# A change to a kernel

A Trainium2 kernel in raw Bass. Each change is traced through the code before it is run; then its result is given, and at the end why.

## The inputs

From the reference program:

~~~python
kernel_name = 'mk_rec_standalone_d1_rec_r8_0d7084'
~~~

The reference program's inputs, by name, type and shape:

~~~text
r_conts: float32 [2048, 13]
r_cates: int32 [2048, 26]
L0_rec_combs: float32 [2048, 741]
L0_rec_emb_table: float32 [12500, 64]
L0_rec_W1: float32 [3237, 1024]
L0_rec_b1: float32 [1024]
L0_rec_ln1_g: float32 [1024]
L0_rec_ln1_b: float32 [1024]
L0_rec_W2: float32 [1024, 1024]
L0_rec_b2: float32 [1024]
L0_rec_ln2_g: float32 [1024]
L0_rec_ln2_b: float32 [1024]
L0_rec_Wout: float32 [1024, 1]
L0_rec_bout: float32 [1]
~~~

## The kernel

This version passes the check below. Parts that the changes do not touch are left out, as marked.

~~~python
from contextlib import ExitStack
import numpy as np
import concourse.bass as bass
from concourse import mybir
F32 = mybir.dt.float32
F32R = mybir.dt.float32r
I32 = mybir.dt.int32
U32 = mybir.dt.uint32
ALU = mybir.AluOpType
ACT = mybir.ActivationFunctionType
P = 128
BATCH = 2048
TILES = BATCH // P
CONT = 13
CATE = 26
FIELDS = CONT + CATE
DIM = 64
VOCAB = 12500
HID = 1024
HALF = HID // 2
EPS = 1e-5
PAIR_ROW0 = FIELDS * DIM
EK = CATE * DIM // P
CC = CONT * CATE
NN = CONT * (CONT - 1) // 2
CONT_AT = CC + NN
FT = 3
PART = CONT_AT + CONT + 1 - FT * P
PART_PAD = 59
PACKED = FT * P + PART_PAD
V_AT = CONT_AT - FT * P
CATE_PAIRS = CATE * (CATE - 1) // 2
NF = 6
FK = 1
KT = EK + NF
K2 = HID // P
W2_AT = 4
W2_EARLY = 3
Y_PART = 2
Y_PARTS = K2 // Y_PART
GROUPS = ((0, 4), (4, 7), (7, 10), (10, 13))
NG = len(GROUPS)
SAMPLES = 4
QUAD = 32
E_ROWS = QUAD - CATE
E_LOW = CONT - E_ROWS
E_COLS = CONT + E_LOW
E_SLOTS = E_COLS // SAMPLES
MOVE = CATE + E_SLOTS
WIDE = MOVE * SAMPLES
STEPS = P // SAMPLES // 2
FILLS = 4
PER_FILL = STEPS // FILLS
V_TILES = (CONT + 1) // 2
V_FIRST = (V_TILES - 1, 0, 1, 2)
V_BEHIND = {9: 3, 10: 4, 11: 5}
TABLE_BEHIND = 6
V_LAST = 5
IN_FLIGHT = 4
PAIR_BREAKS = (4, 8, 13, 18)
COPIES = 4
COPY_ROWS = VOCAB // COPIES
COPY_RUN = 25
STEADY = (0, "own 1", 1, 2, 3, "factor prev", 4, "own 2", "late prev", 13, 14, "own 3", 15, 16, 17, 18, 5,
          "gram 0", 6, "gram 1", 7, "gram 2", 8, "gram 3", 9, 10, "next 0", 11, 12)
FIRST = (0, 1, 2, 3, "own 1", 4, 5, 6, "v 3", "own 2", "v 4", 7, 8, "v 5", "own 3", 9, 10, "gram 0", "gram 1", 11,
         "gram 2", "gram 3", "next 0", 12)
SECOND = (0, 1, 2, 3, "factor prev", "own 1", 13, 14, 4, "late prev", 15, 5, 6, "own 2", 16, 17, 18, 7, "own 3", 8, 9,
          "gram 0", "gram 1", 10, "gram 2", "gram 3", 11, "next 0", 12)
LAST = (0, "own 1", 1, 2, 3, "factor prev", 4, "own 2", "late prev", 13, 14, 15, "own 3", 16, 17, 18, 5,
        "gram 0", "gram 1", 6, "gram 2", 7, "gram 3", 8, 9, 10, 11, "factor", 12)
EMB_WAIT = {a: g + 1 for g, (a, b) in enumerate(GROUPS)}
def cont_at(i):
    return i * (FIELDS - 1) - i * (i - 1) // 2
def cate_at(f):
    return f * (CATE - 1) - f * (f - 1) // 2
def nn_at(i):
    return i * (CONT - 1) - i * (i - 1) // 2
def feature_tiles():
    cate0 = PAIR_ROW0 + CONT_AT
    return [(s, PAIR_ROW0 + P * s) for s in range(FT)] + [(FT + 1, cate0), (FT + 2, cate0 + P)]
def mixed_tile():
    left = CATE_PAIRS - 2 * P
    even, row = left // 16 * 16, PAIR_ROW0 + CONT_AT + 2 * P
    return [(0, CONT_AT - FT * P, PAIR_ROW0 + FT * P), (PART_PAD, even, row),
            (PART_PAD + even, left - even, row + even), (PART, PART_PAD - PART, PAIR_ROW0)]
def feature_rows():
    return np.arange(VOCAB, VOCAB + P, dtype=np.int32).reshape(P, FK)
def build(nc, conts, cates, emb, W1, b1, g1, be1, W2, b2, g2, be2, Wout, bout, rows, out):
    table = nc.dram_tensor("table_scratch", (VOCAB + P, DIM), F32, kind="Internal").ap()
    h1_dram = nc.dram_tensor("h1_scratch", (P, TILES, HID), F32, kind="Internal").ap()
    with ExitStack() as memory:
        def sb(name, shape, dt=F32, ctx=memory):
            return ctx.enter_context(nc.sbuf_tensor(name, shape, dt))
        def sem(name):
            return memory.enter_context(nc.semaphore(name))
        raw = ExitStack()
        raw_hi = [sb(f"raw_hi{k}", [P, HID], F32, raw) for k in range(KT)]
        raw_lo = [sb(f"raw_lo{k}", [P, HID], F32, raw) for k in range(KT)]
        spare = sb("spare", [P, 2 * STEPS * P], F32, raw)
        cc_dots, cc_rows = [sb(name, [P, NF * P], F32, raw)[:, 0:E_COLS * QUAD].rearrange("p (e b) -> p e b", b=QUAD)
                            for name in ("cc_dots", "cc_rows")]
        raw.close()
        w1_hi = sb("w1_hi", [P, KT, HID], F32R)
        w1_lo = sb("w1_lo", [P, KT, HID], F32R)
        g_still = sb("g_still", [P, P, QUAD], F32R)
        f_slots = sb("f_slots", [P, 2, NF, P], F32R)
        g_move = sb("g_move", [P, MOVE, P], F32R)
        x_hl = sb("x_hl", [P, 2, EK, P], F32R)
        xb = sb("xb", [P, CATE * DIM])
        dots = sb("dots", [P, CATE, QUAD])
        chosen = dots[:, :, :].rearrange("p g b -> p (g b)")[:, 0:CATE_PAIRS]
        parts = dots[:, EK:CATE, :].rearrange("p g b -> p (g b)")
        vbd = parts[:, 0:V_TILES * CONT].rearrange("p (n i) -> p n i", i=CONT)
        e_cols = parts[:, 128:128 + E_COLS]
        e_low = parts[:, 160:160 + 4 * SAMPLES]
        feats = sb("feats", [P, PACKED])
        h1_row = sb("h1_row", [P, HID])
        pairs = h1_row[:, 0:CATE * QUAD].rearrange("p (g b) -> p g b", b=QUAD)
        conts_sb = sb("conts_sb", [P, TILES * CONT])
        c1 = sb("c1", [P, CONT])
        idx_all = sb("idx_all", [P, TILES * CATE], U32)
        idx = idx_all[:, 0:2 * CATE].rearrange("p (x f) -> p x f", x=2)
        rows_sb = sb("rows_sb", [P, FK], I32)
        limit = sb("limit", [P, FK])
        last_row = sb("last_row", [P, DIM])
        last_col = sb("last_col", [DIM, 1])
        ee_bc = sb("ee_bc", [P, NN])
        ident = sb("ident", [P, P])
        small = sb("small", [P, 4 * 4])
        bn = small[:, 0:12].rearrange("p (h s) -> p h s", h=2)
        mv = small[:, 12:14]
        bout_bc = small[:, 14:15]
        st = sb("st", [P, 8])
        logit, prob = conts_sb[:, 0:TILES], conts_sb[:, TILES:2 * TILES]
        g1_col = sb("g1_col", [P, K2])
        be1_col = sb("be1_col", [P, K2])
        spare_at = [0]
        def lent(n):
            spare_at[0] += n
            return spare[:, spare_at[0] - n:spare_at[0]]
        cates_sb = lent(TILES * CATE).bitcast(I32)
        cates_f = lent(TILES * CATE)
        shift = lent(TILES * CATE)
        eT = lent(CONT)
        ee = lent(NN)[0:DIM, :]
        ones = lent(P)[0:DIM, :]
        e13 = lent(2 * DIM)[0:CONT, :].rearrange("p (a d) -> p a d", a=2)
        y_hi = w1_hi[:, 0:2, :].rearrange("p a (k b) -> p a k b", k=K2)
        y_lo = w1_lo[:, 0:2, :].rearrange("p a (k b) -> p a k b", k=K2)
        h1 = raw_hi[2:4]
        y = raw_lo[2][:, :].rearrange("p (k b) -> p k b", k=K2)
        h2 = raw_lo[3][:, :]
        w2_hi, w2_lo = w1_hi[:, W2_AT:W2_AT + K2, :], w1_lo[:, W2_AT:W2_AT + K2, :]
        n2 = raw_lo[12:14]
        a2 = raw_lo[14:16]
        r2 = raw_lo[16][:, :]
        b2_bc, g2_bc, be2_bc, wout_bc = [raw_hi[k][:, :] for k in range(12, 16)]
        def pb(name):
            return memory.enter_context(nc.psum_tensor(name, [P, 2, HALF], F32))
        acc = [pb("acc0"), pb("acc1")]
        tr = pb("tr")
        gr = pb("gr")
        cates_in = sem("cates_in")
        conts_in = sem("conts_in")
        e13_in = sem("e13_in")
        rows_in = sem("rows_in")
        last_col_in = sem("last_col_in")
        last_spread = sem("last_spread")
        last_row_done = sem("last_row_done")
        filled = sem("filled")
        table_in = [sem(f"table_in{n}") for n in range(COPIES)]
        last_rows_in = sem("last_rows_in")
        idx_step = sem("idx_step")
        idx_done = sem("idx_done")
        ident_ready = sem("ident_ready")
        w1_in = [sem(f"w1_in{k}") for k in range(KT)]
        v_rows_in = [sem(f"v_rows_in{n}") for n in range(V_TILES)]
        b1_in = sem("b1_in")
        v_in = sem("v_in")
        w1_rounded = sem("w1_rounded")
        w1_split = sem("w1_split")
        v_done = sem("v_done")
        eT_ready = sem("eT_ready")
        setup = sem("setup")
        vbd_ready = sem("vbd_ready")
        ee_ready = sem("ee_ready")
        s_ready = sem("s_ready")
        setup_done = sem("setup_done")
        gathered = [sem(f"gathered{g}") for g in range(NG)]
        trans_ready = sem("trans_ready")
        ts_hi = sem("ts_hi")
        ts_lo = sem("ts_lo")
        conts_done = sem("conts_done")
        cc_turned = sem("cc_turned")
        cc_whole = sem("cc_whole")
        feat_done = sem("feat_done")
        f_trans = sem("f_trans")
        f_hi = sem("f_hi")
        f_lo = sem("f_lo")
        gram_ready = sem("gram_ready")
        xg_hi = sem("xg_hi")
        xg_lo = sem("xg_lo")
# ... lines 204 to 241 left out
        LN_STEPS = 8
        def at(x):
            return slice(x, x + 1) if isinstance(x, int) else bass.ds(x, 1)
        block = memory.enter_context(nc.Block())
        def stands_alone(eng):
            eng.sem_inc(passed, 1)
        def last_psum():
            return gr[:, 0, 0:DIM]
        def t_bank(g):
            return (tr[:, 0, :], gr[:, 1, :])[g % 2]
        def gram_part(q, s):
            banks = (gr, tr)[q % 2][QUAD * s:QUAD * (s + 1), :, 0:PER_FILL * WIDE]
            return banks.rearrange("p u (c g s) -> p s u c g", c=PER_FILL, s=SAMPLES)[:, s, :, :, 0:CATE]
        def cc_part(q, half):
            at = slice(half * P // 2, (half + 1) * P // 2)
            banks = (gr, tr)[q % 2][at, :, 0:PER_FILL * WIDE].rearrange("p u (c w) -> p u c w", c=PER_FILL)
            to = cc_dots[at, :, :].rearrange("p e (u j) -> p u j e", u=2)
            return to[:, :, PER_FILL * q:PER_FILL * (q + 1), :], banks[:, :, :, SAMPLES * CATE:WIDE]
        def dots_part(q, s):
            to = dots[QUAD * s:QUAD * (s + 1), :, :].rearrange("p g (u j) -> p u j g", u=2)
            return to[:, :, PER_FILL * q:PER_FILL * (q + 1), :]
        def still_to(h, a, b, of):
            return g_still[DIM * h:DIM * (h + 1), :, of + 2 * a:2 * b:2].rearrange("p (j s) f -> p s j f", s=SAMPLES)
        def still_from(a, b, of):
            return x_hl[DIM * of:DIM * (of + 1), 0, a:b, :].rearrange("p k (s j) -> p s j k", s=SAMPLES)
        def still_psum(g, of):
            a, b = GROUPS[g]
            bank = t_bank(g)[DIM * of:DIM * (of + 1), 0:(b - a) * P]
            return bank.rearrange("p (k s j) -> p s j k", k=b - a, s=SAMPLES)
        def move_part(n, of, to):
            a, b = GROUPS[n]
            return (g_move[DIM * to:DIM * (to + 1), of + 2 * a:2 * b:2, :],
                    x_hl[DIM * of:DIM * (of + 1), 0, a:b, :])
        def late_view(h):
            return f_slots[:, h, FT:NF, :].rearrange("p k b -> p (k b)")
        def late_psum():
            return gr[:, 0, 0:3 * P]
        def factor_view(h):
            return f_slots[:, h, 0:FT, :].rearrange("p k b -> p (k b)")
        def factor_psum():
            return tr[:, 1, 0:FT * P]
        def tail_view(h):
            return f_slots[0:PART_PAD, h, FT, :]
        def tail_psum():
            return gr[0:PART_PAD, 0, 3 * P:4 * P]
        def sums2(par):
            return acc[par]
        def load_h1(eng, x, par):
            if not isinstance(x, int) or x >= 2:
                eng.wait_ge(t2_ready, x - 1)
                stands_alone(eng)
            eng.dma_start(h1[par][:, :], h1_dram[:, at(x), :].rearrange("p o n -> p (o n)")).then_inc(h1_in[par], 16)
        def v_rows(n):
            m = min(P, CONT * DIM - n * P)
            return raw_hi[EK + n][0:m, :] if n < NF else h1_row[0:m, :]
        @block.sync
        def _(sp):
            with nc.allow_non_contiguous_dma(reason="a row to the partitions"):
                sp.dma_start(last_col[:, :], emb[VOCAB - 1:VOCAB, :].rearrange("o d -> d o")).then_inc(last_col_in, 16)
            sp.dma_start(e13[:, 0, :], emb[0:CONT, :]).then_inc(e13_in, 16)
            def v_load(n):
                return v_rows(n), W1[n * P:n * P + v_rows(n).shape[0], :], v_rows_in[n]
            def table_copy(n):
                part = slice(n * COPY_ROWS, (n + 1) * COPY_ROWS)
                runs = [t[part, :].rearrange("(a r) d -> a (r d)", r=COPY_RUN) for t in (table, emb)]
                return runs[0], runs[1], table_in[n]
            loads = [v_load(n) for n in V_FIRST]
# ... lines 309 to 317 left out
            for n, (to, of, landed) in enumerate(loads):
# ... lines 319 to 322 left out
                if n == 2 * IN_FLIGHT:
                    sp.wait_ge(last_row_done, 1)
                    sp.dma_start(table[VOCAB:VOCAB + P, :], last_row[:, :]).then_inc(last_rows_in, 16)
                if n >= IN_FLIGHT:
                    sp.wait_ge(loads[n - IN_FLIGHT][2], 16)
# ... lines 328 to 358 left out
            sp.wait_ge(out_done, 16)
        @block.gpsimd
        def _(pool):
            nc.gpsimd.memset(ident[:, :], 0.0).then_inc(ident_ready, 1)
            pool.wait_ge(ident_ready, 1)
            nc.gpsimd.affine_select(out=ident[:, :], in_=ident[:, :], compare_op=ALU.not_equal, fill=1.0,
                                    base=0, pattern=[[-1, P]], channel_multiplier=1).then_inc(ident_ready, 1)
            def progress(x, f):
                if f == 7:
                    pool.wait_ge(f_trans, x - 1)
                    stands_alone(pool)
                elif f == 10:
                    pool.wait_ge(l_trans, x - 1)
                    stands_alone(pool)
                elif f == 14:
                    pool.wait_ge(trans_ready, NG * x)
                    stands_alone(pool)
                elif f in (21, 23, 25):
                    pool.wait_ge(gram_ready, FILLS * (x - 1) + (f - 19) // 2)
                    stands_alone(pool)
            def table_whole():
                for n in range(COPIES):
                    pool.wait_ge(table_in[n], 16)
                pool.wait_ge(last_rows_in, 16)
            def gather(x, par, first=False, tied=False):
                pool.wait_ge(idx_done, x + 1)
                stands_alone(pool)
                for g, (a, b) in enumerate(GROUPS):
                    bounded = first and g < NG - 1
                    if bounded:
                        pool.wait_ge(filled, g + 1)
                    elif first:
                        pool.wait_ge(idx_done, 2)
                        table_whole()
                    else:
                        pool.wait_ge(trans_ready, NG * (x - 1) + g + 1)
                        stands_alone(pool)
                    for f in range(2 * a, 2 * b):
                        if tied:
                            progress(x, f)
                        to = xb[:, f * DIM:(f + 1) * DIM]
                        at_row = bass.IndirectOffsetOnAxis(ap=idx[:, par, f:f + 1], axis=0)
                        if bounded:
                            done = nc.gpsimd.indirect_dma_start(out=to, out_offset=None, in_=emb, in_offset=at_row,
                                                                bounds_check=VOCAB - 1, oob_is_err=False)
                        else:
                            done = nc.gpsimd.indirect_dma_start(out=to, out_offset=None, in_=table, in_offset=at_row)
                        done.then_inc(gathered[g], 16)
            gather(0, 0, first=True)
            gather(1, 1)
            with pool.Fori(0, (TILES - 2) // 2) as i:
                for u in range(2):
                    gather(2 * i + (2 + u), u, tied=True)
            def affine2(x, par):
                pool.wait_ge(n2_ready, x + 1)
                if not isinstance(x, int) or x >= 2:
                    pool.wait_ge(logit_done, x - 1)
                nc.gpsimd.tensor_tensor(a2[par][:, :], n2[par][:, :], g2_bc, ALU.mult).then_inc(a2_mul, 1)
                pool.wait_ge(a2_mul, x + 1)
                nc.gpsimd.tensor_tensor(a2[par][:, :], a2[par][:, :], be2_bc, ALU.add).then_inc(a2_ready, 1)
            pool.wait_ge(par_in, 16 * 4)
            for x in range(2):
                affine2(x, x)
            with pool.Fori(0, (TILES - 4) // 2) as i:
                for u in range(2):
                    affine2(2 * i + (2 + u), u)
        @block.tensor
        def _(pe):
            def three(o, a, b, w, v, first, last):
                nc.tensor.matmul(o, a, w, start=first, stop=False)
                nc.tensor.matmul(o, a, v, start=False, stop=False)
                return nc.tensor.matmul(o, b, w, start=False, stop=last)
            def stationary(h, kt):
                return x_hl[:, h, kt, :] if kt < EK else f_slots[:, h, kt - EK, :]
            def half_k_tile(par, kt, h):
                return three(acc[par][:, h, :], stationary(0, kt), stationary(1, kt),
                             w1_hi[:, kt, h * HALF:(h + 1) * HALF],
                             w1_lo[:, kt, h * HALF:(h + 1) * HALF], kt == 0, kt == KT - 1)
            def transpose_group(x, g, first=False):
                a, b = GROUPS[g]
                n = 16 * 2 * (b - a)
                pe.wait_ge(gathered[g], n * x + n)
                if g >= 2:
                    pe.wait_ge(xg_lo, NG * x + g - 1)
                elif not first:
                    all_taken(x - 1)
                for kt in range(a, b):
                    last = nc.tensor.transpose(t_bank(g)[:, (kt - a) * P:(kt - a + 1) * P],
                                               xb[:, kt * P:(kt + 1) * P], ident[:, :])
                last.then_inc(trans_ready, 1)
            def all_taken(x):
                pe.wait_ge(taken_act, FILLS * x + FILLS)
                pe.wait_ge(taken_dve, FILLS * x + FILLS)
            def factor(x):
                pe.wait_ge(feat_done, x + 1)
                all_taken(x)
                for t in range(FT):
                    last = nc.tensor.transpose(tr[:, 1, t * P:(t + 1) * P], feats[:, t * P:(t + 1) * P], ident[:, :])
                last.then_inc(f_trans, 1)
            def late(x):
                pe.wait_ge(chosen_done, x + 1)
                for n, a in enumerate((CATE_PAIRS - P, 0, P)):
                    nc.tensor.transpose(gr[:, 0, n * P:(n + 1) * P], chosen[:, a:a + P], ident[:, :])
                nc.tensor.transpose(gr[0:PART_PAD, 0, 3 * P:4 * P], feats[:, FT * P:PACKED],
                                    ident[:, :]).then_inc(l_trans, 1)
            def gram(x, q, first=False):
                if q >= 2:
                    pe.wait_ge(taken_act, FILLS * x + q - 1)
                    pe.wait_ge(taken_dve, FILLS * x + q - 1)
                elif q == 1:
                    if not first:
# ... lines 470 to 490 left out
            def v_product(n):
                pe.wait_ge(v_rows_in[n], 16)
                rows_n = v_rows(n)
                for h in range(2):
                    done = nc.tensor.matmul(acc[1][0:CONT, h, :], vbd[0:rows_n.shape[0], n, :],
                                            rows_n[:, h * HALF:(h + 1) * HALF],
                                            start=n == V_FIRST[0], stop=n == V_LAST)
                if n == V_LAST:
                    done.then_inc(v_done, 1)
            v_product(V_FIRST[0])
            pe.wait_ge(ee_ready, 1)
            nc.tensor.matmul(tr[:, 1, 0:NN], ones, ee, start=True, stop=True).then_inc(s_ready, 1)
            for n in V_FIRST[1:]:
                v_product(n)
            pe.wait_ge(setup_done, 1)
            transpose_group(0, 0, first=True)
            def share(x, what, first, last):
                if what == "own 1":
                    transpose_group(x, 1, first)
                elif what == "own 2":
                    transpose_group(x, 2)
                elif what == "own 3":
                    transpose_group(x, 3)
                elif what in ("v 3", "v 4", "v 5"):
                    v_product(int(what[-1]))
                elif what in ("gram 0", "gram 1", "gram 2", "gram 3"):
                    gram(x, int(what[-1]), first)
                elif what == "factor":
                    factor(x)
                elif what == "next 0" and not last:
                    transpose_group(x + 1, 0)
                elif what == "factor prev":
                    factor(x - 1)
                elif what == "late prev":
                    late(x - 1)
            def k_tile(x, par, kt):
                if kt in EMB_WAIT:
                    pe.wait_ge(ts_lo, NG * x + EMB_WAIT[kt])
                if kt == EK:
                    pe.wait_ge(f_lo, x + 1)
                if kt == EK + FT:
                    pe.wait_ge(tail_lo, x + 1)
                for h in range(2):
                    done = half_k_tile(par, kt, h)
                if kt == KT - 1:
                    done.then_inc(acc_ready, 1)
                return done
            def iteration(x, par, order=STEADY, first=False, last=False):
                if not isinstance(x, int) or x >= 2:
                    pe.wait_ge(norm_act, x - 1)
                    pe.wait_ge(norm_dve, x - 1)
                elif x == 1:
                    pe.wait_ge(v_in, 1)
                for what in order:
                    if isinstance(what, str):
                        share(x, what, first, last)
                    elif what < EK:
                        if first:
                            pe.wait_ge(w1_split, what + 1)
                        done = k_tile(x, par, what)
                        if last:
                            done.then_inc(w1_free, 1)
                    else:
                        if isinstance(x, int) and x == 1:
                            pe.wait_ge(w1_split, what + 1)
                        k_tile(x - 1, 1 - par, what)
                if last:
                    for kt in range(EK, KT):
                        if kt == EK + 2:
                            late(x)
                            transpose2(0, 0)
                        done = k_tile(x, par, kt)
                        if kt < KT - 1:
                            done.then_inc(w1_free, 1)
                    product2(0, 0, first=True)
            def transpose2(x, par):
                t = tr if par == 0 else gr
                if isinstance(x, int) and x < 2:
                    pe.wait_ge(*((f_lo, TILES), (tail_lo, TILES))[par])
                pe.wait_ge(h1_in[par], 8 * x + 16 - 8 * par)
                if not isinstance(x, int) or x >= 2:
                    pe.wait_ge(y_ready, K2 * (x - 1))
                for k in range(K2):
                    last = nc.tensor.transpose(t[:, k // 4, (k % 4) * P:(k % 4 + 1) * P],
                                               h1[par][:, k * P:(k + 1) * P], ident[:, :])
                last.then_inc(t2_ready, 1)
# ... lines 577 to 606 left out
            iteration(0, 0, FIRST, first=True)
            iteration(1, 1, SECOND)
            iteration(2, 0)
            with pe.Fori(0, (TILES - 4) // 2) as i:
# ... lines 611 to 622 left out
        def _(act):
            def h1_store(x):
                act.wait_ge(norm_act, x + 1)
                act.wait_ge(norm_dve, x + 1)
                stands_alone(act)
                act.dma_start(h1_dram[:, at(x), :].rearrange("p o n -> p (o n)"), h1_row[:, :]).then_inc(h1_out, 16)
            act.dma_start(cates_sb, cates.rearrange("(p x) f -> p (x f)", x=TILES)).then_inc(cates_in, 16)
            act.dma_start(e13[:, 1, :], emb[0:CONT, :]).then_inc(e13_in, 16)
            def split_group(x, g):
                a, b = GROUPS[g]
                n = (b - a) * P
                act.wait_ge(trans_ready, NG * x + g + 1)
                nc.scalar.copy(x_hl[:, 0, a:b, :].rearrange("p k b -> p (k b)"), t_bank(g)[:, 0:n]).then_inc(ts_hi, 1)
            def still_copies(x, n):
                a, b = GROUPS[n]
                act.wait_ge(ts_hi, NG * x + n + 1)
                for of in range(2):
                    nc.scalar.copy(still_to(0, a, b, of), still_from(a, b, of))
            def move_copies(x, n, which=(0, 1, 2, 3)):
                for m in which:
                    to, x_hi = move_part(n, m // 2, m % 2)
                    last = nc.scalar.mul(to, x_hi, 2.0) if m % 2 else nc.scalar.copy(to, x_hi)
                if which[-1] == 3:
                    last.then_inc(xg_hi, 1)
            def gram_copies(x, n):
                still_copies(x, n)
                move_copies(x, n)
            def factor_hi(x):
                act.wait_ge(f_trans, x + 1)
                nc.scalar.copy(factor_view(0), factor_psum()).then_inc(f_hi, 1)
            def late_features_hi(x):
                act.wait_ge(l_trans, x + 1)
                nc.scalar.copy(late_view(0), late_psum()).then_inc(late_hi, 1)
            def tail_features_hi(x):
                act.wait_ge(late_lo, x + 1)
                nc.scalar.copy(tail_view(0), tail_psum()).then_inc(tail_hi, 1)
            def take_dots(x, q, first=False):
                act.wait_ge(gram_ready, FILLS * x + q + 1)
                if q == 0 and not first:
                    act.wait_ge(l_trans, x)
                for s in range(2):
                    nc.scalar.mul(dots_part(q, s), gram_part(q, s), 0.5)
                nc.scalar.copy(*cc_part(q, 0)).then_inc(taken_act, 1)
            def root(x):
                act.wait_ge(ln, LN_STEPS * x + 3)
                nc.scalar.activation(st[:, 1:2], st[:, 0:1], ACT.Sqrt).then_inc(sqrt_done, 1)
            def norm1(x, par, rooted=False):
                if not rooted:
                    root(x)
                act.wait_ge(ln, LN_STEPS * x + 8)
                act.wait_ge(chosen_done, x + 1)
                if not isinstance(x, int) or x >= 1:
                    act.wait_ge(h1_out, 16 * x)
                nc.scalar.activation(h1_row[:, 0:HALF], acc[par][:, 0, :], ACT.Identity,
                                     bias=st[:, 7:8], scale=st[:, 6:7]).then_inc(norm_act, 1)
            def w1_hi_part(k):
                act.wait_ge(w1_in[k], 16 * (len(mixed_tile()) if k == EK + FT else 1))
                if k == EK + FT:
                    act.wait_ge(b1_in, 16)
                    act.wait_ge(v_in, 1)
                nc.scalar.copy(w1_hi[:, k, :], raw_lo[k][:, :]).then_inc(w1_rounded, 1)
            def w1_hi_parts(*ks):
                for k in ks:
                    w1_hi_part(k)
            def fill(g):
                a, b = GROUPS[g]
                to = xb[:, 2 * a * DIM:2 * b * DIM].rearrange("p (f d) -> p f d", d=DIM)
                nc.scalar.copy(to, last_psum().unsqueeze(1).to_broadcast([P, 2 * (b - a), DIM])).then_inc(filled, 1)
            act.wait_ge(last_spread, 1)
            for g in range(NG - 1):
                fill(g)
            nc.scalar.copy(last_row[:, :], last_psum()).then_inc(last_row_done, 1)
            w1_hi_parts(0, 1, 2, 3, 4, 5)
            split_group(0, 0)
            w1_hi_part(6)
            act.wait_ge(setup_done, 1)
            gram_copies(0, 0)
            split_group(0, 1)
            gram_copies(0, 1)
            w1_hi_parts(7, 8)
            def copy_v():
                act.wait_ge(v_done, 1)
                nc.scalar.copy(raw_lo[EK + FT][V_AT:V_AT + CONT, :],
                               acc[1][0:CONT, :, :].rearrange("p h n -> p (h n)")).then_inc(v_in, 1)
            def w2_hi_part(k):
                act.wait_ge(w2_in[k], 16)
                nc.scalar.copy(w2_hi[:, k, :], raw_lo[W2_AT + k][:, :]).then_inc(w2_hi_done, 1)
            def last_features(x):
                factor_hi(x)
                act.wait_ge(w1_free, W2_AT)
                for k in range(W2_EARLY):
                    w2_hi_part(k)
                late_features_hi(x)
                tail_features_hi(x)
            def first_tile():
                split_group(0, 2)
                gram_copies(0, 2)
                w1_hi_parts(9, 10, 11, 12)
                split_group(0, 3)
                gram_copies(0, 3)
                copy_v()
                for q in range(FILLS):
                    take_dots(0, q, first=True)
                split_group(1, 0)
                w1_hi_parts(13, 14, 15, 16, 17, 18)
                factor_hi(0)
                split_group(1, 1)
                still_copies(1, 0)
                move_copies(1, 0, (0, 1))
                late_features_hi(0)
                move_copies(1, 0, (2, 3))
                tail_features_hi(0)
            def second_tile():
                gram_copies(1, 1)
                split_group(1, 2)
                gram_copies(1, 2)
                split_group(1, 3)
                gram_copies(1, 3)
                root(0)
                take_dots(1, 0)
                norm1(0, 0, rooted=True)
                h1_store(0)
                for q in range(1, FILLS):
                    take_dots(1, q)
                split_group(2, 0)
            def iteration(x, par, last=False):
                gram_copies(x, 0)
                split_group(x, 1)
                gram_copies(x, 1)
                factor_hi(x - 1)
                split_group(x, 2)
                late_features_hi(x - 1)
                still_copies(x, 2)
                tail_features_hi(x - 1)
                move_copies(x, 2, (0, 1))
                split_group(x, 3)
                move_copies(x, 2, (2, 3))
                gram_copies(x, 3)
                root(x - 1)
                take_dots(x, 0)
                norm1(x - 1, 1 - par, rooted=True)
                h1_store(x - 1)
                for q in range(1, FILLS):
                    take_dots(x, q)
                if last:
                    last_features(x)
                else:
                    split_group(x + 1, 0)
            first_tile()
            second_tile()
            iteration(2, 0)
            with act.Fori(0, (TILES - 4) // 2) as i:
                for u in range(2):
                    iteration(2 * i + (3 + u), 1 - u)
            iteration(TILES - 1, 1, last=True)
            def relu1(x, par):
                t = tr if par == 0 else gr
                act.wait_ge(t2_ready, x + 1)
# ... lines 781 to 790 left out
            def y_round(x, par, n):
                part = slice(Y_PART * n, Y_PART * (n + 1))
                act.wait_ge(y_ready, K2 * x + Y_PART * (n + 1))
                nc.scalar.copy(y_hi[:, par, part, :], y[:, part, :]).then_inc(y_hi_done, 1)
            def norm2(x, par):
                root(x + TILES)
                act.wait_ge(ln, LN_STEPS * x + (LN_STEPS * TILES + 8))
                if not isinstance(x, int) or x >= 2:
                    act.wait_ge(a2_mul, x - 1)
                nc.scalar.activation(n2[par][:, :], h2, ACT.Identity,
                                     bias=st[:, 7:8], scale=st[:, 6:7]).then_inc(n2_ready, 1)
            act.wait_ge(w1_free, 4)
            act.wait_ge(g1_in, 48)
# ... lines 804 to 806 left out
            relu1(1, 1)
            norm1(TILES - 1, 1)
            h1_store(TILES - 1)
            act.wait_ge(acc_ready, TILES)
# ... lines 811 to 823 left out
        def _(dve):
            TT = nc.vector.tensor_tensor
            TS = nc.vector.tensor_scalar
            STT = nc.vector.scalar_tensor_tensor
            done = [0]
            def step(ins):
                done[0] += 1
                ins.then_inc(setup, 1)
            def spread(view, at, *dims):
                return bass.AP(view.tensor, view.offset + at, [view.ap[0], *[list(d) for d in dims]])
            def indices(x, par):
                dve.wait_ge(idx_step, 5)
                nc.vector.tensor_copy(idx[:, par, :].unsqueeze(1),
                                      idx_all[:, :].rearrange("p (x f) -> p x f", f=CATE)[:, at(x), :]
                                      ).then_inc(idx_done, 1)
            step(nc.vector.memset(parts[:, 128:192], 0.0))
            step(nc.vector.memset(vbd[:, :, :], 0.0))
            step(nc.vector.memset(ones, 1.0))
            step(nc.vector.memset(feats[:, CONT_AT + CONT:CONT_AT + CONT + 1], 1.0))
            step(nc.vector.memset(feats[:, CONT_AT + CONT + 1:PACKED], 0.0))
            def wrapped(n, a, b, to):
                x, s = cates_sb[:, a:b], shift[:, a:b]
                TS(s, x, 0.0, float(VOCAB), ALU.is_lt, ALU.mult).then_inc(idx_step, 1)
                dve.wait_ge(idx_step, n + 1)
                return STT(to, x, -float(VOCAB), s, ALU.max, ALU.add)
# ... lines 849 to 852 left out
            step(nc.vector.tensor_copy(eT, tr[:, 0, 0:CONT]))
            dve.wait_ge(setup, done[0])
            vflat = vbd[:, :, :].rearrange("p n i -> p (n i)")
            hop = CONT + 2
            nc.vector.tensor_copy(vflat[0:DIM, 0::hop], eT[0:DIM, 0::2])
            nc.vector.tensor_copy(vflat[DIM:P, 1::hop], eT[DIM:P, 1::2]).then_inc(vbd_ready, 1)
            for i in range(CONT - 1):
                last = TS(ee[:, nn_at(i):nn_at(i + 1)], eT[0:DIM, i + 1:CONT], eT[0:DIM, i:i + 1], None, ALU.mult)
            last.then_inc(ee_ready, 1)
            nc.vector.tensor_copy(e_cols[0:DIM, 0:CONT], eT[0:DIM, :])
            step(nc.vector.tensor_copy(e_cols[DIM:P, 0:CONT], eT[DIM:P, :]))
            def constant_columns(k):
                to = g_move[:, CATE + k, :].rearrange("p (s j) -> p s j", s=SAMPLES)
                of = e_cols[:, SAMPLES * k:SAMPLES * (k + 1)]
                return nc.vector.tensor_copy(to, of.unsqueeze(2).to_broadcast([P, SAMPLES, P // SAMPLES]))
            dve.wait_ge(setup, done[0])
            for k in range(3):
                constant_columns(k)
            step(constant_columns(3))
            dve.wait_ge(setup, done[0])
            step(TT(e_low[0:DIM, :].rearrange("p (k s) -> p k s", s=SAMPLES),
                    e_cols[0:DIM, 0:4 * SAMPLES].rearrange("p (k s) -> p k s", s=SAMPLES),
                    g_move[0:DIM, CATE:CATE + 4, 0:P:P // SAMPLES].bitcast(F32), ALU.subtract))
            dve.wait_ge(setup, done[0])
            step(nc.vector.tensor_copy(e_cols[0:DIM, CONT:E_COLS], e_low[0:DIM, 0:E_LOW]))
            dve.wait_ge(setup, done[0])
            constant_columns(3)
            step(constant_columns(4))
# ... lines 881 to 884 left out
            dve.wait_ge(idx_step, 4)
            TS(idx_all[:, rest].bitcast(I32), cates_f[:, rest], limit[:, 0:1], None, ALU.min).then_inc(idx_step, 1)
            dve.wait_ge(idx_step, 5)
            dve.sem_inc(idx_done, 1)
            dve.wait_ge(s_ready, 1)
            dve.wait_ge(setup, done[0])
            nc.vector.tensor_copy(ee_bc[:, :], tr[:, 1, 0:NN])
            TS(g_still[0:DIM, :, CATE:QUAD], e_low[0:DIM, E_LOW:CONT].unsqueeze(1).to_broadcast([DIM, P, E_ROWS]),
               2.0, None, ALU.mult)
            nc.vector.memset(g_still[DIM:P, :, CATE:QUAD].bitcast(F32), 0.0).then_inc(setup_done, 1)
            def split_group(x, g):
                a, b = GROUPS[g]
                n = (b - a) * P
                dve.wait_ge(ts_hi, NG * x + g + 1)
                TT(x_hl[:, 1, a:b, :].rearrange("p k b -> p (k b)"), t_bank(g)[:, 0:n],
                   x_hl[:, 0, a:b, :].rearrange("p k b -> p (k b)").bitcast(F32), ALU.subtract).then_inc(ts_lo, 1)
            def still_low(x, g):
                a, b = GROUPS[g]
                dve.wait_ge(ts_hi, NG * x + g + 1)
                for of in range(2):
                    last = TT(still_to(1, a, b, of), still_psum(g, of), still_from(a, b, of).bitcast(F32), ALU.subtract)
                last.then_inc(xg_lo, 1)
            def w1_lo_part(k):
                dve.wait_ge(w1_rounded, k + 1)
                if k >= 1:
                    dve.wait_ge(w1_split, k)
                TT(w1_lo[:, k, :], raw_lo[k][:, :], w1_hi[:, k, :].bitcast(F32),
                   ALU.subtract).then_inc(w1_split, 1)
            def cont_features(x, first=False):
# ... lines 914 to 918 left out
                row = conts_sb[:, :].rearrange("p (x f) -> p x f", f=CONT)[:, at(x), :]
                nc.vector.tensor_copy(feats[:, CONT_AT:CONT_AT + CONT].unsqueeze(1), row)
                nc.vector.tensor_copy(c1[:, :].unsqueeze(1), row).then_inc(conts_done, 1)
                dve.wait_ge(conts_done, x + 1)
                for i in range(CONT - 1):
                    STT(feats[:, cont_at(i):cont_at(i) + CONT - 1 - i], ee_bc[:, nn_at(i):nn_at(i + 1)],
                        c1[:, i:i + 1], c1[:, i + 1:CONT], ALU.mult, ALU.mult)
            def turn_dots(x):
                dve.wait_ge(taken_act, FILLS * x + FILLS)
                dve.wait_ge(taken_dve, FILLS * x + FILLS)
                if not isinstance(x, int) or x >= 1:
                    dve.wait_ge(h1_out, 16 * x)
                nc.vector.transpose(pairs[:, :, :], dots[:, :, :]).then_inc(pairs_done, 1)
                nc.vector.transpose(cc_rows[:, :, :], cc_dots[:, :, :]).then_inc(cc_turned, 1)
            def cate_features(x):
# ... lines 934 to 936 left out
                TT(cc_rows[:, E_LOW:CONT, 0:CATE], cc_rows[:, E_LOW:CONT, 0:CATE],
                   pairs[:, :, CATE:QUAD].rearrange("p f i -> p i f"), ALU.add).then_inc(cc_whole, 1)
                dve.wait_ge(cc_whole, x + 1)
                for i in range(0, CONT, 2):
                    n = min(2, CONT - i)
                    at0 = cont_at(i) + CONT - 1 - i
                    to = spread(feats[:, :], at0, (FIELDS - 2 - i, n), (1, CATE))
                    last = TT(to, cc_rows[:, i:i + n, 0:CATE], c1[:, i:i + n].unsqueeze(2).to_broadcast([P, n, CATE]),
                              ALU.mult)
                last.then_inc(feat_done, 1)
            def factor_lo(x):
                dve.wait_ge(f_hi, x + 1)
                TT(factor_view(1), factor_psum(), factor_view(0).bitcast(F32),
                   ALU.subtract).then_inc(f_lo, 1)
            def late_features_lo(x):
                dve.wait_ge(late_hi, x + 1)
                TT(late_view(1), late_psum(), late_view(0).bitcast(F32),
                   ALU.subtract).then_inc(late_lo, 1)
            def tail_features_lo(x):
                dve.wait_ge(tail_hi, x + 1)
                TT(tail_view(1), tail_psum(), tail_view(0).bitcast(F32), ALU.subtract).then_inc(tail_lo, 1)
            def take_dots(x, q, first=False):
                dve.wait_ge(gram_ready, FILLS * x + q + 1)
                if q == 0 and not first:
                    dve.wait_ge(l_trans, x)
                for s in range(2, SAMPLES):
                    TS(dots_part(q, s), gram_part(q, s), 0.5, None, ALU.mult)
                nc.vector.tensor_copy(*cc_part(q, 1)).then_inc(taken_dve, 1)
            def cate_pairs(x, amid=None):
                dve.wait_ge(pairs_done, x + 1)
                S = pairs[:, :, :]
                for f in range(CATE - 1):
                    if f in PAIR_BREAKS:
                        last.then_inc(pair_parts, 1)
                        dve.wait_ge(pair_parts, len(PAIR_BREAKS) * x + PAIR_BREAKS.index(f) + 1)
                        stands_alone(dve)
                        if f == PAIR_BREAKS[1] and amid is not None:
                            amid()
                    last = TT(chosen[:, cate_at(f):cate_at(f + 1)], S[:, f, f + 1:CATE], S[:, f + 1:CATE, f], ALU.add)
                last.then_inc(chosen_done, 1)
            def layer_norm(x, rows, used, between=None, after_mean=None, behind_root=None):
                b = LN_STEPS * x
                for h in range(2):
                    if between is not None:
                        between(h)
                    last = nc.vector.bn_stats(bn[:, h, :], rows[:, h, :])
# ... lines 983 to 986 left out
                dve.wait_ge(ln, b + 2)
                TS(st[:, 0:1], mv[:, 1:2], EPS, None, ALU.add).then_inc(ln, 1)
                if after_mean is not None:
                    after_mean()
                if behind_root is not None:
                    behind_root()
                dve.wait_ge(sqrt_done, x + 1)
                nc.vector.reciprocal(st[:, 2:3], st[:, 1:2]).then_inc(ln, 1)
                dve.wait_ge(ln, b + 4)
                STT(st[:, 3:4], st[:, 2:3], st[:, 2:3], st[:, 0:1], ALU.mult, ALU.mult).then_inc(ln, 1)
                dve.wait_ge(ln, b + 5)
                TS(st[:, 4:5], st[:, 3:4], -0.5, 1.5, ALU.mult, ALU.add).then_inc(ln, 1)
                dve.wait_ge(ln, b + 6)
                if used is not None:
                    dve.wait_ge(*used)
                TT(st[:, 6:7], st[:, 2:3], st[:, 4:5], ALU.mult).then_inc(ln, 1)
                dve.wait_ge(ln, b + 7)
                if after_mean is not None:
                    return
                STT(st[:, 7:8], mv[:, 0:1], -1.0, st[:, 6:7], ALU.mult, ALU.mult).then_inc(ln, 1)
            def norm1(x, par, behind_root=None):
                dve.wait_ge(acc_ready, x + 1)
                first = isinstance(x, int) and x == 0
                layer_norm(x, acc[par], None if first else (norm_act, x), behind_root=behind_root)
                dve.wait_ge(chosen_done, x + 1)
                if not first:
                    dve.wait_ge(h1_out, 16 * x)
                TS(h1_row[:, HALF:HID], acc[par][:, 1, :], mv[:, 0:1], st[:, 6:7],
                   ALU.subtract, ALU.mult).then_inc(norm_dve, 1)
            def w1_lo_parts(*ks):
                for k in ks:
                    w1_lo_part(k)
            w1_lo_parts(0, 1, 2, 3, 4, 5)
            split_group(0, 0)
            w1_lo_part(6)
            still_low(0, 0)
            cont_features(0, first=True)
            split_group(0, 1)
            still_low(0, 1)
            w1_lo_parts(7, 8)
            def w2_lo_part(k):
                dve.wait_ge(w2_hi_done, k + 1)
                TT(w2_lo[:, k, :], raw_lo[W2_AT + k][:, :], w2_hi[:, k, :].bitcast(F32),
                   ALU.subtract).then_inc(w2_done, 1)
            def last_features(x):
                turn_dots(x)
                cate_features(x)
                factor_lo(x)
                cate_pairs(x)
                w2_lo_part(0)
                late_features_lo(x)
                tail_features_lo(x)
                w2_lo_part(1)
            def first_tile():
                split_group(0, 2)
                still_low(0, 2)
                w1_lo_parts(9, 10, 11, 12)
                split_group(0, 3)
                still_low(0, 3)
                indices(2, 0)
                for q in range(FILLS):
                    take_dots(0, q, first=True)
                split_group(1, 0)
                turn_dots(0)
                cate_features(0)
                w1_lo_parts(13, 14)
                factor_lo(0)
                split_group(1, 1)
                cate_pairs(0)
                w1_lo_parts(15, 16)
                late_features_lo(0)
                tail_features_lo(0)
                still_low(1, 0)
            def second_tile():
                w1_lo_parts(17, 18)
                split_group(1, 2)
                still_low(1, 1)
                still_low(1, 2)
                cont_features(1)
                split_group(1, 3)
                still_low(1, 3)
                indices(3, 1)
                norm1(0, 0, lambda: take_dots(1, 0))
                for q in range(1, FILLS):
                    take_dots(1, q)
                turn_dots(1)
                split_group(2, 0)
            def iteration(x, par, last=False):
                cate_features(x - 1)
                still_low(x, 0)
                cate_pairs(x - 1, lambda: split_group(x, 1))
                still_low(x, 1)
                factor_lo(x - 1)
                split_group(x, 2)
                late_features_lo(x - 1)
                still_low(x, 2)
                tail_features_lo(x - 1)
                split_group(x, 3)
                still_low(x, 3)
                cont_features(x)
                if not isinstance(x, int) or x < TILES - 2:
                    indices(x + 2, par)
                norm1(x - 1, 1 - par, lambda: take_dots(x, 0))
                for q in range(1, FILLS):
                    take_dots(x, q)
                if last:
                    last_features(x)
                else:
                    turn_dots(x)
                    split_group(x + 1, 0)
            first_tile()
            second_tile()
            iteration(2, 0)
            with dve.Fori(0, (TILES - 6) // 2) as i:
                for u in range(2):
                    iteration(2 * i + (3 + u), 1 - u)
            iteration(TILES - 3, 1)
            iteration(TILES - 2, 0)
            iteration(TILES - 1, 1, last=True)
            def split_y(x, par):
                for n in range(Y_PARTS):
                    part = slice(Y_PART * n, Y_PART * (n + 1))
                    dve.wait_ge(y_hi_done, Y_PARTS * x + n + 1)
                    TT(y_lo[:, par, part, :], y[:, part, :], y_hi[:, par, part, :].bitcast(F32),
                       ALU.subtract).then_inc(y_split, 1)
            def add_b2(x, par):
                dve.wait_ge(acc2_ready, x + 1)
                if not isinstance(x, int) or x >= 1:
                    dve.wait_ge(n2_ready, x)
                TT(h2.rearrange("p (h n) -> p h n", h=2), sums2(par)[:, :, :],
                   b2_bc.rearrange("p (h n) -> p h n", h=2), ALU.add).then_inc(h2_done, 1)
            def norm2(x):
                dve.wait_ge(h2_done, x + 1)
                layer_norm(x + TILES, h2.rearrange("p (h n) -> p h n", h=2), None)
            def last_sums(x, par):
                def half(h):
                    if h == 0:
                        dve.wait_ge(first_half, 1)
                    else:
                        dve.wait_ge(acc2_ready, x + 1)
                    TT(h2[:, h * HALF:(h + 1) * HALF], sums2(par)[:, h, :], b2_bc[:, h * HALF:(h + 1) * HALF],
                       ALU.add).then_inc(half_sum, 1)
                    dve.wait_ge(half_sum, h + 1)
                dve.wait_ge(a2_mul, x)
                layer_norm(x + TILES, h2.rearrange("p (h n) -> p h n", h=2), None, half, lambda: centred(x, par))
            def centred(x, par):
                STT(a2[par][:, :], h2, mv[:, 0:1], g2_bc, ALU.subtract, ALU.mult).then_inc(a2_mul, 1)
            def affine2_whole(x, par, first=True):
                dve.wait_ge(a2_ready, x)
                if first:
                    centred(x, par)
                dve.wait_ge(a2_mul, x + 1)
                STT(a2[par][:, :], a2[par][:, :], st[:, 6:7], be2_bc, ALU.mult, ALU.add).then_inc(a2_ready, 1)
            def product_out(x, par):
                dve.wait_ge(a2_ready, x + 1)
                if not isinstance(x, int) or x >= 1:
                    dve.wait_ge(logit_done, x)
                STT(r2, a2[par][:, :], 0.0, wout_bc, ALU.max, ALU.mult,
                    accum_out=logit[:, at(x)]).then_inc(logit_done, 1)
            split_y(0, 0)
            for k in range(2, K2):
                w2_lo_part(k)
            norm1(TILES - 1, 1)
            dve.wait_ge(acc_ready, TILES)
            split_y(1, 1)
# ... lines 1152 to 1173 left out
_INS = ["r_conts", "r_cates", "L0_rec_emb_table", "L0_rec_W1", "L0_rec_b1", "L0_rec_ln1_g", "L0_rec_ln1_b",
        "L0_rec_W2", "L0_rec_b2", "L0_rec_ln2_g", "L0_rec_ln2_b", "L0_rec_Wout", "L0_rec_bout"]
def kernel(**inputs):
# ... lines 1177 to 1180 left out
    for name in _INS:
        a = np.ascontiguousarray(inputs[name])
        arrays[f"in_{name}"] = a
        args.append(nc.dram_tensor(f"in_{name}", a.shape, mybir.dt.from_np(a.dtype), kind="ExternalInput").ap())
    arrays["feature_rows"] = feature_rows()
    args.append(nc.dram_tensor("feature_rows", (P, FK), I32, kind="ExternalInput").ap())
    args.append(nc.dram_tensor("out", (BATCH, 1), F32, kind="ExternalOutput").ap())
# ... lines 1188 to 1191 left out
~~~

## The check

Each version is built for the chip and then run in the instruction-level simulator with its race detector on. The run must end, and the outputs must be finite and agree with the reference within bounds. A version can fail by a data race, a semaphore race, a deadlock, NaN or inf, wrong values, a read of memory that it has not written, or a refusal by the build. The simulator fills memory that was never written with NaN and refuses most reads of bytes that still belong to an earlier tile.

## Change 1, to the kernel above

~~~diff
--- before.py
+++ after.py
@@ -65,7 +65,7 @@
           "gram 0", 6, "gram 1", 7, "gram 2", 8, "gram 3", 9, 10, "next 0", 11, 12)
 FIRST = (0, 1, 2, 3, "own 1", 4, 5, 6, "v 3", "own 2", "v 4", 7, 8, "v 5", "own 3", 9, 10, "gram 0", "gram 1", 11,
          "gram 2", "gram 3", "next 0", 12)
-SECOND = (0, 1, 2, 3, "factor prev", "own 1", 13, 14, 4, "late prev", 15, 5, 6, "own 2", 16, 17, 18, 7, "own 3", 8, 9,
+SECOND = (0, 1, 2, "factor prev", "own 1", 3, 13, 14, 4, "late prev", 15, 5, 6, "own 2", 16, 17, 18, 7, "own 3", 8, 9,
           "gram 0", "gram 1", 10, "gram 2", "gram 3", 11, "next 0", 12)
 LAST = (0, "own 1", 1, 2, 3, "factor prev", 4, "own 2", "late prev", 13, 14, 15, "own 3", 16, 17, 18, 5,
         "gram 0", "gram 1", 6, "gram 2", 7, "gram 3", 8, 9, 10, 11, "factor", 12)
@@ -125,6 +125,7 @@
         limit = sb("limit", [P, FK])
         last_row = sb("last_row", [P, DIM])
         last_col = sb("last_col", [DIM, 1])
+        zero_idx = sb("zero_idx", [QUAD, 1], U32)
         ee_bc = sb("ee_bc", [P, NN])
         ident = sb("ident", [P, P])
         small = sb("small", [P, 4 * 4])
@@ -165,6 +166,8 @@
         conts_in = sem("conts_in")
         e13_in = sem("e13_in")
         rows_in = sem("rows_in")
+        zeros = sem("zeros")
+        zero_rows_in = sem("zero_rows_in")
         last_col_in = sem("last_col_in")
         last_spread = sem("last_spread")
         last_row_done = sem("last_row_done")
@@ -404,6 +407,13 @@
                         else:
                             done = nc.gpsimd.indirect_dma_start(out=to, out_offset=None, in_=table, in_offset=at_row)
                         done.then_inc(gathered[g], 16)
+            def first_rows():
+                nc.gpsimd.memset(zero_idx[:, :], 0).then_inc(zeros, 1)
+                pool.wait_ge(zeros, 1)
+                nc.gpsimd.indirect_dma_start(
+                    out=last_row[0:QUAD, :], out_offset=None, in_=emb,
+                    in_offset=bass.IndirectOffsetOnAxis(ap=zero_idx[:, 0:1], axis=0)).then_inc(zero_rows_in, 16)
+            first_rows()
             gather(0, 0, first=True)
             gather(1, 1)
             with pool.Fori(0, (TILES - 2) // 2) as i:
@@ -688,9 +698,12 @@
                 a, b = GROUPS[g]
                 to = xb[:, 2 * a * DIM:2 * b * DIM].rearrange("p (f d) -> p f d", d=DIM)
                 nc.scalar.copy(to, last_psum().unsqueeze(1).to_broadcast([P, 2 * (b - a), DIM])).then_inc(filled, 1)
+            act.wait_ge(setup, 4)
+            nc.scalar.activation(st[:, 1:2], feats[:, CONT_AT + CONT:CONT_AT + CONT + 1], ACT.Sqrt)
             act.wait_ge(last_spread, 1)
             for g in range(NG - 1):
                 fill(g)
+            act.wait_ge(zero_rows_in, 16)
             nc.scalar.copy(last_row[:, :], last_psum()).then_inc(last_row_done, 1)
             w1_hi_parts(0, 1, 2, 3, 4, 5)
             split_group(0, 0)
@@ -740,9 +753,10 @@
                 gram_copies(1, 3)
                 root(0)
                 take_dots(1, 0)
+                take_dots(1, 1)
                 norm1(0, 0, rooted=True)
                 h1_store(0)
-                for q in range(1, FILLS):
+                for q in range(2, FILLS):
                     take_dots(1, q)
                 split_group(2, 0)
             def iteration(x, par, last=False):
@@ -1040,9 +1054,10 @@
             def first_tile():
                 split_group(0, 2)
                 still_low(0, 2)
-                w1_lo_parts(9, 10, 11, 12)
+                w1_lo_parts(9, 10)
                 split_group(0, 3)
                 still_low(0, 3)
+                w1_lo_parts(11, 12)
                 indices(2, 0)
                 for q in range(FILLS):
                     take_dots(0, q, first=True)
@@ -1066,8 +1081,11 @@
                 split_group(1, 3)
                 still_low(1, 3)
                 indices(3, 1)
-                norm1(0, 0, lambda: take_dots(1, 0))
-                for q in range(1, FILLS):
+                def first_takes():
+                    take_dots(1, 0)
+                    take_dots(1, 1)
+                norm1(0, 0, first_takes)
+                for q in range(2, FILLS):
                     take_dots(1, q)
                 turn_dots(1)
                 split_group(2, 0)
~~~

### Trace

1. Hunks in diff order.
 - `SECOND`: k-tile 3 of tile 1 moves behind "factor prev" and "own 1" (PE order; banks acc1, tr, gr).
 - New SBUF `zero_idx` [32, 1] U32.
 - New semaphores `zeros`, `zero_rows_in`.
 - `first_rows()` on Pool: memset of `zero_idx`, then an indirect DMA from `emb` into `last_row[0:32]`.
 - Act: wait `setup` 4, Sqrt from the ones column of `feats` into `st[:, 1:2]`; wait `zero_rows_in` 16 before the `last_row` copy.
 - Act `second_tile`: `take_dots(1, 1)` before `norm1(0)`; the later loop starts at 2.
 - DVE `first_tile`: `w1_lo` 11 and 12 move behind `split_group(0, 3)` and `still_low(0, 3)`.
 - DVE `second_tile`: `first_takes` does q=0 and q=1 behind the root; loop from 2.

2. `SECOND`. The list still names 0 to 18 once each (0-11 and 12 for tile 1, 13-18 for tile 0). Does k-tile 3 meet its operand later on? It reads `x_hl[:, :, 3, :]`, group 0 of tile 1. The next writer is `split_group(2, 0)`, which waits for `trans_ready` 9, incremented by "next 0" far behind 3 on the PE. The Trainium skill states that matmuls start and complete in program order, so the read precedes the overwrite. `EMB_WAIT` has keys 0, 4, 7, 10; the wait for group 0 stays at k-tile 0, ahead of 3.

3. Could the earlier "factor prev" and "own 1" wait on something behind k-tile 3? `factor(0)` waits `feat_done` 1 and `taken_*` 4. DVE reaches `cate_features(0)` after `split_group(1, 0)` and `turn_dots(0)`; those need "next 0" of `FIRST` and the takes of tile 0. "own 1" waits `gathered[1]` and `all_taken(0)`. None needs k-tile 3. The acc1 accumulation is only interrupted by writes to tr, gr and acc0, which are other banks: four tensors of two banks make eight. No `first_mm` clears acc1 in between.

4. Space, in bytes per partition. The closed `raw` stack is 38*4096 + 16384 + 6144 = 178176, and w1_hi, w1_lo, g_still, f_slots fill the same 178176. Then g_move 15872 (207 Ki-range: 194048), x_hl 13312 (207360), xb 6656 (214016), dots 3328 (217344), feats 1772 (219116), h1_row 4096 (223212), conts_sb 832 (224044), c1 52, idx_all 1664 (225760), rows_sb, limit, last_col 12, last_row 256 (226028), ee_bc 312, ident 512, small, st, g1_col, be1_col 160: 227012. With `zero_idx` 227016; if each were rounded to 32 bytes, 227196. The physical 224 KiB is 229376, so 2180 remain. The kernel already exceeds the usual 208 KiB, so the descriptor scratch must be set otherwise; that line is in the left-out part of `kernel`. The growth is 4 to 32 bytes. It fits the memory; the exact ceiling is not printed.

5. Does `zero_idx`, placed between `last_col` and `ee_bc`, shift an aliased region? The overlays (raw against w1, g_still, f_slots) lie wholly below; the views of `dots`, `h1_row`, `small` are made from their own tensors. Offsets above move by a multiple of 4. Alignment holds.

6. `first_rows`. Who writes the indices? `memset(zero_idx, 0).then_inc(zeros, 1)` then `pool.wait_ge(zeros, 1)`: ordered before the descriptor generation reads them. Row 0 of `emb` is in range; output [32, 64] matches one index per partition. A GpSimd memset to SBUF and an indirect DMA from GpSimd are legal. `zero_idx` is never rewritten.

7. The landing bytes: `last_row[0:32]` also gets the Act copy of `last_psum()`. `act.wait_ge(zero_rows_in, 16)` comes first, and 16 is the full count of that single DMA. So the copy overwrites all 128 partitions after the gather landed, and SP's `table[VOCAB:...]` store waits `last_row_done`. The table's extra rows keep the last-row value, not row 0. `zero_rows_in` and `zeros` have one incrementer each.

8. New wait cycle? Pool reaches `first_rows` after only `ident_ready`, before any wait on Act, so Act's added wait is met unconditionally. The fills that `gather(0, 0)` needs come before that wait on Act anyway.

9. Sqrt warm-up. `setup` is incremented by `step` on DVE; the fourth step is `memset(feats[:, CONT_AT + CONT:...], 1.0)`. Before it come the zeroing of `parts`, `vbd`, `ones`. Can increment 5 stand in for 4? All come from one DVE queue, strict FIFO, and the fifth memset follows the fourth. So 4 implies the ones column is written; sqrt(1) is finite. No DVE wait precedes these memsets, so the wait is met.

10. Is the ones column or `st[:, 1:2]` hit by a neighbour? `cont_features` writes up to CONT_AT+CONT exclusive; memset five starts one past. `st[:, 1:2]` is next written by `root(0)`, on Act itself, after `ln` 3; DVE's path to `ln` 3 passes waits on `w1_rounded` and `ts_hi`, incremented by later Act instructions. DVE reads it only after `sqrt_done`, which the warm-up does not increment. The count of `sqrt_done` stays x+1.

11. `w1_lo` move. `w1_split` values: k=9, 10 give 10, 11 before `split_group(0, 3)`; 11, 12 give 12, 13 after. PE in `FIRST`: "own 3" comes before 9 and 10, so Act's `split_group(0, 3)` gets `trans_ready` 4 without 11 or 12; DVE's `ts_hi` 4 follows. PE k-tile 10 needs `w1_split` 11: given earlier. k-tile 11 comes after "gram 1" and waits 12, issued by DVE after `still_low(0, 3)`, which waits only `ts_hi`. DVE's takes, which need the grams, come after 11 and 12. No cycle. Act's `w1_hi` 9-12 remain ahead, so `w1_rounded` 12, 13 exist. `w1_lo_part(k)` still waits `w1_split` k in ascending order.

12. Takes, counts. Tile 1, q=1 waits `gram_ready` 6. Act: root(0), q=0, q=1, norm1(0), store, q=2, 3; DVE: through `ln` 3, q=0, q=1, `sqrt_done` 1, `ln` 4 to 8, norm, q=2, 3. Each q occurs once on each engine; `taken_act` and `taken_dve` end at 8.

13. Can q=1 deadlock? `ln` needs `acc_ready` 1, from k-tile 18 of tile 0, before "gram 0" in `SECOND`. Then "gram 0", "gram 1" are adjacent on the PE. Act issues root before q=0, so DVE's `sqrt_done` is not held by the takes. PE's "gram 2" and "gram 3" need `taken` 5 and 6, of which 6 is now given sooner. On the PE only `iteration(2)` waits for norm of tile 0. The body of `gram` for q=1 is partly left out; nothing printed ties it to norm1(0).

14. Does early q=1 overwrite live data? It writes `dots`, aliased by `chosen`; `late(0)` has read that, since q=0 waited `l_trans` 1 on the same engine. `cc_dots` occupies the bytes of `f_slots[:, 0]` (172032 on): k-tiles 13-18 of tile 0 read those before "gram 0" on the PE, and `gram_ready` 6 orders the write behind them. `h1_row` is untouched by takes. `turn_dots(1)` keeps its waits for 8 and `h1_out`.

15. PSUM: Act reads partitions 0-63, DVE 64-127 of gr or tr, different quadrants; `norm1` reads acc0. PE next rewrites tr in "gram 3", after both `taken` reach 6.

16. Weighing. No printed line gives a fault. The riskiest new access is q=1's write to `cc_dots` over `f_slots`, closed by `dve.wait_ge(gram_ready, ...)` and its Act twin behind k-tile 18. The remaining doubts are the unseen part of `gram` and the exact space ceiling. The forecast is a pass.

Verdict before the run: it passes the check (chance of passing: 88 in 100).

### Result

The version passed the check. It also gave the right result on a Trainium2 chip.

## Why change 1 passed

A near version failed with a data race:

~~~text
RaceCondition: Single-core race (core 0)
WRITE(g_still) without proper synchronization with prior op READ(spare) which is Activation instruction #3, but this WRITE is only synchronized with Activation instructions through #0.
Prior Instruction I-2492 : ACT Activation wait:S[setup]>=3 out=[dt.float32@st_set+1:[[8, 64], [1, 1]]] in=[dt.float32@spare_set+1339:[[4096, 64], [1, 1]], 0, 1, 0] func=ActivationFunctionType.Sqrt 
[cut]
~~~

From that version to this one:

~~~diff
--- before.py
+++ after.py
@@ -699,6 +699,6 @@
                 to = xb[:, 2 * a * DIM:2 * b * DIM].rearrange("p (f d) -> p f d", d=DIM)
                 nc.scalar.copy(to, last_psum().unsqueeze(1).to_broadcast([P, 2 * (b - a), DIM])).then_inc(filled, 1)
-            act.wait_ge(setup, 3)
-            nc.scalar.activation(st[0:DIM, 1:2], ones[:, 0:1], ACT.Sqrt)
+            act.wait_ge(setup, 4)
+            nc.scalar.activation(st[:, 1:2], feats[:, CONT_AT + CONT:CONT_AT + CONT + 1], ACT.Sqrt)
             act.wait_ge(last_spread, 1)
             for g in range(NG - 1):
~~~

The added Sqrt on Act was the easiest place to break, because of the bytes it reads. It reads `feats[:, CONT_AT + CONT:CONT_AT + CONT + 1]`, a column in a tensor of its own that DVE sets to 1.0 in the fourth `step`. `act.wait_ge(setup, 4)` puts the read behind that write. No printed line writes that column again, so no later write has to be ordered behind the Sqrt's read.

The near version read `ones[:, 0:1]` with `act.wait_ge(setup, 3)`. `ones` is lent from `spare`, and `spare` lies in the closed `raw` stack, whose bytes `g_still` takes over. The message names that pair: READ(`spare`) by the Act Sqrt and WRITE(`g_still`), synchronized with Act only through #0. The write is likely DVE's setup write to `g_still[0:DIM, :, CATE:QUAD]`: the message's element 1339 is row 41, column 27 of `g_still`, read on partitions 0-63, and no other printed write covers it there. The Sqrt increments no semaphore, and the printed waits of DVE ahead of that write are on no semaphore that a later Act instruction increments. `ones` was written in time; what was missing is an order between its read and the reuse of its bytes.

The result `st[:, 1:2]` is safe: `root(0)` rewrites it on Act after `ln` 3, which DVE reaches only behind waits on `w1_rounded` and `ts_hi`, incremented by later Act instructions, and DVE reads it only after `sqrt_done`, which the added Sqrt does not increment. The rule comes from the message and the code's overlay.

The trace in hindsight. The forecast was right. Steps 9 and 10 decide it: the ones column is written before the read and no printed line rewrites it; they do not contrast it with the lent `ones`. Step 4's sum for the closed `raw` stack stands: 38*4096 is 155648, `spare` is 2*16*128*4 = 16384, and two tensors of 6*128*4 = 3072 make the 6144, in all 178176. Its later phrase "(207 Ki-range: 194048)" is false: 194048 bytes is 189.5 KiB. Its "if each were rounded to 32 bytes, 227196" is false too: 227196 is not a multiple of 32, and the listed tensors so rounded come to 227168, which leaves 2208 and not 2180. Step 9 is false where it counts `ones` among the zeroed tensors: the third step sets `ones` to 1.0; its count of the steps stands. The pass settles the doubts on the space ceiling and the unseen part of `gram`. Step 13 rested partly on those left-out lines.

To carry over. When an instruction is added only to warm up an engine, check its input for lent or overlaid bytes: its read must be ordered before the next owner's write, not only after its own writer.
